# A change to a kernel

A Trainium2 kernel in raw Bass. Each change is traced through the code before it is run; then its result is given, and at the end why.

## The inputs

From the reference program:

~~~python
kernel_name = 'mk_prb_d2_jaxref_r8_7fa0b8'
~~~

The reference program's inputs, by name, type and shape:

~~~text
L0_attn_x: float32 [8, 512, 128]
L0_attn_Wk: float32 [128, 128]
L0_attn_Wq: float32 [128, 128]
L0_attn_Wv: float32 [128, 128]
L0_attn_Wo: float32 [128, 128]
L0_attn_bo: float32 [128]
L0_attn_kln_w: float32 [8]
L0_attn_kln_b: float32 [8]
L0_attn_qln_w: float32 [8]
L0_attn_qln_b: float32 [8]
L0_ffn_norm_gamma: float32 [128]
L0_ffn_slot_norm_gamma: float32 [128]
L0_ffn_slot_embeds: float32 [8, 64, 128]
L0_ffn_w1: float32 [8, 128, 512]
L0_ffn_b1: float32 [8, 512]
L0_ffn_w2: float32 [8, 512, 128]
L0_ffn_b2: float32 [8, 128]
L1_attn_w_q12: float32 [128, 256]
L1_attn_w_k12: float32 [128, 256]
L1_attn_w_v: float32 [128, 128]
L1_attn_lambda_q1: float32 [128]
L1_attn_lambda_k1: float32 [128]
L1_attn_lambda_q2: float32 [128]
L1_attn_lambda_k2: float32 [128]
L1_ffn_ln1_weight: float32 [128]
L1_ffn_ln1_bias: float32 [128]
L1_ffn_ln2_weight: float32 [128]
L1_ffn_ln2_bias: float32 [128]
L1_ffn_qkv_weight: float32 [256, 128]
L1_ffn_proj_weight: float32 [128, 128]
L1_ffn_router_weight: float32 [128, 8]
L1_ffn_moe_w1: float32 [8, 128, 512]
L1_ffn_moe_w2: float32 [8, 512, 128]
~~~

## The kernel

This version passes the check below. Parts that the changes do not touch are left out, as marked.

~~~python
from contextlib import ExitStack
import concourse.bass as bass
from concourse import mybir
ALU = mybir.AluOpType
ACT = mybir.ActivationFunctionType
F32 = mybir.dt.float32
F32R = mybir.dt.float32r
BF16 = mybir.dt.bfloat16
I32 = mybir.dt.int32
X = mybir.AxisListType.X
P = 128
B, T, D = 8, 512, 128
NT = T // P
TILES = B * NT
H, HD = 16, 8
# ... lines 16 to 29 left out
        self.eng, self.sem, self.start, self.n, self.it, self.per = eng, sem, 0, 0, 0, 0
# ... lines 31 to 35 left out
    def link(self, ins):
        self.n += 1
        ins.then_inc(self.sem, 1)
        self.eng.wait_ge(self.sem, self.it * self.per + (self.start + self.n))
def at(half, par, per, n):
    return half * (2 * per) + (par * per + n)
G = 4
NG = H // G
PART_AT = ((slice(0, 3), slice(3, 6, 2), 4), (slice(2, 5), slice(1, 6, 4), 0))
MAX_AT = 6 * HD
SL = 32
QL = 64
class Rounds:
    def __init__(self, times, ahead, period, length, streams):
        items, self.early, self.period = [], set(), period
        for time, item in times:
# ... lines 52 to 55 left out
        self.order = [item for _, item in sorted(items)]
        self.streams = {name: [x for x in self.order if belongs(x)] for name, belongs in streams.items()}
    def place(self, stream, it, item):
# ... lines 59 to 63 left out
        item = (kind, g % self.period, i)
# ... lines 65 to 68 left out
    def place_before(self, stream, item, step, first, last=False):
# ... lines 70 to 78 left out
    def value(self, stream, it, item, earlier):
        length = len(self.streams[stream])
        n = self.streams[stream].index(item) + 1 if earlier else self.place(stream, it, item)
        return it * length + ((1 if earlier else 2) * length + n)
class Skip:
    def __init__(self, rounds, eng, sem, stream, times=1):
        self.eng, self.sem, self.names, self.times = eng, sem, rounds.streams[stream], times
        self.early = rounds.early
        self.past(-len(self.names))
    def past(self, given):
# ... lines 89 to 91 left out
        if n > given:
            if given > 0:
                self.eng.wait_ge(self.sem, self.times * (len(self.names) + given))
            self.eng.sem_inc(self.sem, self.times * (n - given))
    def after(self, item):
        self.past(self.names.index(item) + 1)
AHEAD = 16.5
PG = 2 * NG
# ... lines 100 to 104 left out
def item_times():
    for g in range(PG):
        for kind, times in OF_GROUP.items():
            for i, time in enumerate(times):
                yield 8 * g + time, (kind, g, i)
        if g % NG == NG - 1:
            for kind, time in OF_LAST_GROUP.items():
                yield 8 * g + time, (kind, g, 0)
    for b in range(PG // NG):
        for kind, times in OF_BATCH.items():
            for n, time in enumerate(times):
                yield 8 * NG * b + time, (kind, b, n)
B_ROUNDS = Rounds(item_times(), AHEAD, PG, 8 * PG, {
    "q": lambda x: x[0] == "q", "k": lambda x: x[0] == "k", "unit": lambda x: x[0] in "qk",
    "m": lambda x: x[0] == "m", "pv": lambda x: x[0] == "pv", "ot": lambda x: x[0] == "pv" and x[2] == NT - 1,
    "rows": lambda x: x[0] == "q" and x[2] == 7, "misc": lambda x: x[0] in "KQZOAW",
# ... lines 121 to 126 stand in the diff
    for b in range(2):
        t0 = 8 * b
        yield t0 - 4.0, ("g", b, 0)
# ... lines 130 to 136 left out
C_ROUNDS = Rounds(c_item_times(), 3.45, 2, 16, {
# ... lines 138 to 198 left out
class Plan:
    def __init__(self, times, streams):
        times = list(times)
        self.order = [item for _, item in sorted(times)]
        self.act_order = [item for _, item in sorted((time + EXP_LATER * (item[0] == "s"), item) for time, item in times)]
        self.streams = {name: [x for x in self.order if x[0] in kinds] for name, kinds in streams.items()}
# ... lines 205 to 218 left out
G_ROUNDS = Rounds(g_item_times(), 0, 2, 12, {
    "t": lambda x: x[0] == "t", "h": lambda x: x[0] == "h", "y": lambda x: x[0] == "y"})
def build(nc, x_in, wqkv_in, wo_in, bo_in, qlnw_in, qlnb_in, klnw_in, klnb_in, gam_in, sgam_in, slots_in,
# ... lines 222 to 224 left out
    with ctx:
        def sb(name, shape, dt=F32, at=None):
            return (at or ctx).enter_context(nc.sbuf_tensor(name, shape, dt))
        def sem(name):
            return ctx.enter_context(nc.semaphore(name))
        pair01 = [ctx.enter_context(nc.psum_tensor(f"banks{i}", [P, 2, 512], F32)) for i in range(4)]
        bank = [pair01[i // 2][:, i % 2, :] for i in range(8)]
# ... lines 232 to 268 left out
        C = lambda name, shape, dt=F32: sb("C_" + name, shape, dt, at=memC)
# ... lines 270 to 288 left out
        csum, crs = C("csum", [P, TILES + 2 * NT]), C("crs", [P, TILES])
        eo = C("eo", [P, B, 4, D])
        cst = C("cst", [P, 2, 4, T])
# ... lines 292 to 296 left out
        C_tp, C_ta, C_td = sem("C_turned_in_psum"), sem("C_turned_act"), sem("C_turned_dve")
        C_lg, C_mx, C_ex, C_sc = sem("C_logits"), sem("C_max"), sem("C_exp"), sem("C_scaled")
        C_sp, C_ss2 = sem("C_slots_psum"), sem("C_slots_sbuf")
# ... lines 300 to 303 left out
        C_pp, C_ps = sem("C_pair_psum"), sem("C_pair_sbuf")
        C_st, C_op, C_os = [sem("C_staged_even"), sem("C_staged_odd")], sem("C_out_psum"), sem("C_out_sbuf")
# ... lines 306 to 313 left out
        ln8 = Bm("ln8", [P, 4, HD])
        n1 = Bm("n1", [P, NT, D])
        qs, ks = Bm("qs", [P, 2, NT, H * QL], BF16), Bm("ks", [P, 2, NT, H * QL], BF16)
        vp = Bm("vp", [P, 2, NT, H * SL])
        kp = Bm("kp", [P, NG, 2, 2, T], BF16)
        kt_ = Bm("kt", [P, 2, 2, T], BF16)
        qt1, qt2 = Bm("qt1", [P, 2, 2, T], BF16), Bm("qt2", [P, 2, 2, T], BF16)
        mneg = Bm("mneg", [P, 2, NT, G])
        pt = Bm("pt", [P, G, NT * (NT + 1) // 2 * P])
        ot = Bm("ot", [P, 2, T])
# ... lines 324 to 330 stand in the diff
        B_s1, B_mx, B_m = sem("B_scores_q"), sem("B_max"), sem("B_max_in_q")
        B_s2, B_ex = sem("B_scores_k"), sem("B_exp")
        B_md, B_pv, B_ot = sem("B_masked"), sem("B_pv"), sem("B_o_in_sbuf")
        B_end = sem("B_over")
        memB.close()
        comb_dram = nc.dram_tensor("comb_dram", (B, P, 4 * T), F32, kind="Internal").ap()
        memQ.close()
        memD = ctx.enter_context(ExitStack())
        Dm = lambda name, shape, dt=F32, at=memD: sb("D_" + name, shape, dt, at=at)
# ... lines 340 to 430 left out
        def _(sp):
# ... lines 432 to 435 left out
            sp.dma_start(bo[:], bo_in.partition_broadcast(P)).then_inc(s_w, 16)
            sp.dma_start(b1[:], b1_in).then_inc(s_w, 16)
            sp.dma_start(b2[:], b2_in).then_inc(s_w, 16)
            def expert_weights(pr, par):
                sp.dma_start(w1[:, par, :], w1_in[bass.ds(pr * (2 * P) + par * P, P), :]).then_inc(C_w[par], 16)
# ... lines 441 to 444 left out
            with sp.Fori(0, B // 2) as hb:
                for par in range(2):
                    sp.wait_ge(C_ta, C_ROUNDS.passed("ta", hb, False, "u", par, 3))
                    sp.dma_start(comb_dram[bass.ds(hb * 2 + par, 1)].squeeze(0),
                                 comb[:, par, :, :].rearrange("p m n -> p (m n)")).then_inc(C_cw[par], 16)
            with sp.Fori(1, EXP // 2) as pr:
                for par in range(2):
                    sp.wait_ge(C_ep, at(pr, par, 1, 0))
# ... lines 453 to 470 stand in the diff
                        rows = slice(QL * r, QL * r + QL)
                        sp.dma_start(kp[rows, g % NG, :, r, :], kt_[rows, g % 2]).then_inc(B_kp[g % NG], 16)
# ... lines 473 to 475 left out
            with sp.Fori(0, B // 2 - 1) as it:
# ... lines 477 to 480 left out
            sp.sem_inc(B_end, 1)
# ... lines 482 to 487 left out
            for n in range(4):
                sp.dma_start(lam[:, n, :], lams_in[n, :].partition_broadcast(P)).then_inc(D_in, 16)
# ... lines 490 to 499 left out
            def load_weights(pr, par):
                sp.dma_start(gw1[:, par, :], mw1_in[bass.ds(pr * (2 * P) + par * P, P), :]).then_inc(G_w[par], 16)
# ... lines 502 to 511 left out
            sp.sem_inc(G_zf, 2)
            with sp.Fori(1, EXP // 2) as pr:
                for par in range(2):
                    sp.wait_ge(G_tp, G_ROUNDS.passed("t", pr - 1, False, "t", par, 2))
                    sp.wait_ge(G_id, at(pr, par, 1, 0) - 1)
# ... lines 517 to 520 left out
                    sp.sem_inc(G_zf, 1)
            sp.wait_ge(G_x[0], 16 * (EXP // 2))
            sp.sem_inc(G_x[0], 16)
            sp.wait_ge(G_w[0], 32 * (EXP // 2))
            sp.sem_inc(G_w[0], 32)
            with sp.Fori(0, B) as b:
                sp.wait_ge(G_xr, b + 1)
                sp.dma_start(out[bass.ds(b * T, T), :].rearrange("(i p) d -> p i d", p=P),
                             x[:, bass.ds(b * NT, NT), :]).then_inc(s_out, 16)
            sp.wait_ge(s_out, 16 * B)
        @block.gpsimd
        def _(pool):
# ... lines 533 to 540 left out
                            pattern=[[-1, P]], channel_multiplier=1).then_inc(s_const, 1)
            for n in range(TILES):
                pool.wait_ge(A_qs, n + 1)
# ... lines 544 to 550 stand in the diff
            own.link(g.tensor_copy(identb[:], ident[:]))
            own.link(g.memset(mask_q[:], 0.0))
            own.link(g.affine_select(out=mask_q[:], in_=mask_q[:], compare_op=ALU.is_ge, fill=NEG, base=0,
                                     pattern=[[-1, P]], channel_multiplier=1))
            g.memset(qs[:], 0.0)
# ... lines 556 to 563 stand in the diff
                own.link(g.tensor_scalar(lnw[:, n].rearrange("p (h c) -> p h c", c=HD), ln8[:, n:n + 1, :].broadcast_to([P, H, HD]),
                                         float(HD) ** -0.5 if n == 0 else 1.0, 0.0, ALU.mult, ALU.add))
                own.link(g.tensor_scalar(lnb[:, n].rearrange("p (h c) -> p h c", c=HD), ln8[:, 2 + n:3 + n, :].broadcast_to([P, H, HD]),
                                         float(HD) ** -0.5 if n == 0 else 1.0, 0.0, ALU.mult, ALU.add))
            pool.wait_ge(B_const, 1)
            def pool_round(it, first, last=False):
                skips = Skip(B_ROUNDS, pool, B_md, "m") if first else None
                def masked(item):
                    _, g_, kt = item
                    pool.wait_ge(B_ex, B_ROUNDS.passed("k", it, item in EARLY, "k", g_, 2 * kt + 1))
                    pool.sem_inc(turns, 1)
# ... lines 575 to 577 left out
                def normed(item, n, padded, ready):
                    _, b, step = item
                    ahead = item in EARLY
                    i0 = (it + ahead) * (2 * NT) + b * NT
                    dst = padded[:, b].rearrange("p t (h s) -> p (t h) s", s=QL)
                    if step == 0:
                        pool.wait_ge(B_mf, B_ROUNDS.passed("misc", it, ahead, "KZ"[1 - n], NG * b + NG - 1 - PG, 0))
                        pool.sem_inc(turns, 1)
# ... lines 586 to 591 left out
                    elif step < 3:
                        pool.sem_inc(turns, 1)
                        own.link(g.tensor_tensor(n1[:], n1[:], (lnw, lnb)[step - 1][:, n].unsqueeze(1)
                                                 .broadcast_to([P, NT, D]), (ALU.mult, ALU.add)[step - 1]))
                    else:
                        pool.sem_inc(turns, 1)
                        flat = n1[:].rearrange("p t (h c) -> p (t h) c", c=HD)
                        parts = dst[:, :, 0:6 * HD].rearrange("p h (a c) -> p h a c", c=HD)
                        if step == 3 or step == 5:
                            at_ = PART_AT[n][(step - 3) // 2]
                            own.link(g.tensor_copy(parts[:, :, at_], flat.unsqueeze(2).broadcast_to(
                                [P, NT * H, len(range(6)[at_]), HD])))
                        elif step == 4:
                            own.link(g.tensor_tensor(flat, flat, parts[:, :, 2], ALU.subtract))
# ... lines 606 to 616 stand in the diff
                            skips.after(item)
                    elif kind == "nk":
                        normed(item, 1, ks, B_ks)
                    elif kind == "nq":
                        normed(item, 0, qs, B_qs)
                    elif kind == "nv":
                        pool.wait_ge(B_pv, B_ROUNDS.passed("pv", it, ahead, "pv", NG * b + NG - 1 - PG, NT - 1))
                        pool.sem_inc(turns, 1)
                        i0 = (it + ahead) * (2 * NT) + b * NT
                        for t in range(NT):
                            ins = g.tensor_copy(vp[:, b, t, :].rearrange("p (h s) -> p h s", s=SL)[:, :, 0:HD],
# ... lines 628 to 630 left out
                    else:
                        if first:
                            pool.wait_ge(C_os, NT * (b + 1) + 4)
                        xb = x[:, bass.ds((it + ahead) * (2 * NT) + b * NT, NT), :]
                        g.tensor_tensor(xb, xb, bo[:].unsqueeze(1).broadcast_to([P, NT, D]), ALU.add).then_inc(B_bo, 1)
# ... lines 636 to 641 left out
            pool.sem_inc(B_end, 1)
# ... lines 643 to 648 left out
            g.tensor_scalar(wqk[:, 0:2 * D], wqk[:, 0:2 * D], DSCALE, 0.0, ALU.mult, ALU.add).then_inc(D_wq, 1)
# ... lines 650 to 659 left out
            def group_products(k, n):
# ... lines 661 to 671 left out
                g.tensor_tensor(prod[:, off:off + w].rearrange("p (t g c) -> p t g c", t=s_ + 1, g=2),
                                qv.broadcast_to([P, s_ + 1, 2, 64]), kv.broadcast_to([P, s_ + 1, 2, 64]),
                                ALU.mult).then_inc(D_ps, 1)
# ... lines 675 to 678 left out
            def group_values(k, n):
# ... lines 680 to 688 left out
                for gg in range(2):
                    g.tensor_tensor(
# ... lines 691 to 693 left out
                        vv.rearrange("p s j (k c) -> p (j k) c s", c=HD), ALU.mult).then_inc(D_pv, 1)
# ... lines 695 to 745 left out
        def _(dve):
# ... lines 747 to 807 left out
            def dve_round_c(it, first):
                skips = {"g": Skip(C_ROUNDS, dve, C_xg, "g"), "l": Skip(C_ROUNDS, dve, C_mx, "l"),
                         "c": Skip(C_ROUNDS, dve, C_sc, "c"), "u": Skip(C_ROUNDS, dve, C_td, "td")} if first else None
                for item in C_ROUNDS.order:
                    kind, b, u = item
                    ahead = item in C_ROUNDS.early
                    if first and not ahead:
                        continue
                    def wait(sem_, stream, *what):
                        dve.wait_ge(sem_, C_ROUNDS.passed(stream, it, ahead, *what))
                    if kind == "g":
# ... lines 819 to 826 left out
                        dve.sem_inc(C_xg, 1)
# ... lines 828 to 836 left out
                    elif kind == "u" and u >= 4:
# ... lines 838 to 840 left out
                        v.tensor_copy(disp[:, :, (u - 4) * P:(u - 3) * P],
                                      bank[C_TURN_BANKS[C_ROUNDS.streams["turn"].index(item) % 3]][:].rearrange(
                                          "p (t n) -> p t n", t=NT)).then_inc(C_td, 1)
# ... lines 844 to 852 left out
            v.reciprocal(crs[:], csum[:, 0:TILES]).then_inc(C_crs, 1)
            v.reciprocal(rst8[:], rst8[:]).then_inc(A_done, 1)
            dve.wait_ge(s_w, 16 * 4)
            dve.sem_inc(C_pp, 2)
            with dve.Fori(0, EXP // 2) as pr:
                for par in range(2):
                    dve.wait_ge(C_ep, at(pr, par, 1, 1) + 1)
                    if par == 0:
                        dve.wait_ge(C_pp, pr * 2 + 2)
                    v.tensor_scalar(pair[:, :, par * SLOTS:(par + 1) * SLOTS],
# ... lines 863 to 876 stand in the diff
                    _, g, i = item
                    qt, hp = divmod(i, 2)
                    dve.wait_ge(B_s1, B_ROUNDS.passed("q", it, item in EARLY, "q", g, i))
                    v.tensor_reduce(mneg[:, g % 2, qt, 2 * hp:2 * hp + 2], banks2[pair_of_banks(item)][:, :, 0:(qt + 1) * P],
                                    X, ALU.max, negate=True).then_inc(B_mx, 1)
                def max_rows(item):
                    _, g, i = item
                    dve.wait_ge(B_mx, B_ROUNDS.passed("q", it, item in EARLY, "q", g, i))
# ... lines 885 to 888 left out
                def normalise(g):
                    dve.wait_ge(B_mf, B_ROUNDS.passed("misc", it, False, "O", g, 0))
                    o = bank[6][:].rearrange("p (t h s) -> p t h s", t=NT, h=G)
                    own.link(v.reciprocal(orc[:], o[:, :, :, HD]))
                    if g % NG == 0:
                        dve.wait_ge(B_mf, B_ROUNDS.passed("misc", it, False, "A", g - 1, 0))
# ... lines 895 to 898 left out
                    dve.sem_inc(B_me, 1)
                def residual(g):
                    dve.wait_ge(B_mf, B_ROUNDS.passed("misc", it, False, "W", g, 0))
                    dve.wait_ge(B_bo, at(it, g // NG, 1, 1))
                    xb = x[:, bass.ds(it * (2 * NT) + (g // NG) * NT, NT), :].rearrange("p t d -> p (t d)")
                    own.link(v.tensor_tensor(xb, bank[6][:], xb, ALU.add))
                    dve.sem_inc(B_me, 1)
                    i0 = it * (2 * NT) + (g // NG) * NT
                    for t in range(NT):
                        ins = v.bn_stats(bn6[:, t, :], x[:, bass.ds(i0 + t, 1), :].squeeze(1))
                    own.link(ins)
                    dve.sem_inc(turns, 1)
                    for t in range(NT):
# ... lines 912 to 922 stand in the diff
                        if i == 7:
                            max_rows(item)
# ... lines 925 to 931 left out
            with dve.Fori(0, B // 2 - 1) as it:
# ... lines 933 to 936 left out
            dve.sem_inc(B_end, 1)
# ... lines 938 to 942 left out
            v.tensor_tensor(var2[:], var2[:], st[:, 0:TILES, 1], ALU.mult).then_inc(D_var, 1)
# ... lines 944 to 947 left out
            def norm_rows(q):
# ... lines 949 to 952 left out
                if q >= 2:
                    dve.wait_ge(D_mf, D_PLAN.nth("misc", "L", q - 2, 0))
# ... lines 955 to 972 left out
            def difference(b, t):
# ... lines 974 to 980 left out
                v.scalar_tensor_tensor(out=pr_[:, u, :], in0=pr_[:, u + 1, :], scalar=dco[:, t % 2:t % 2 + 1],
                                       in1=pr_[:, u, :], op0=ALU.mult, op1=ALU.add).then_inc(D_df, 1)
            def outputs(b):
                dve.wait_ge(D_wf, D_PLAN.nth("w", "w", b, NT - 1))
                v.tensor_tensor(od[:, b * NT:(b + 1) * NT, :], bank[0][:].rearrange("p (t d) -> p t d", d=D),
                                dinv[:, b % 2, :, 0:1].broadcast_to([P, NT, D]), ALU.mult).then_inc(D_oe, 1)
            def group_scores(k, n):
# ... lines 988 to 993 left out
                v.tensor_reduce(sc[:, par, n, :, 0:s_ + 1].rearrange("p h t -> p t h"),
                                prod[:, off:off + (s_ + 1) * P].rearrange("p (t h c) -> p t h c", h=H, c=HD),
                                X, ALU.add).then_inc(D_sr, 1)
# ... lines 997 to 1003 left out
            def group_outputs(k, n):
# ... lines 1005 to 1007 left out
                v.tensor_reduce(gun[:, n, :], prodv[:, off:off + (s_ + 1) * P].rearrange("p (c t) -> p c t", c=P),
                                X, ALU.add).then_inc(D_gr, 1)
# ... lines 1010 to 1048 left out
            def choose(hq):
                h, tiles = hq % 2, slice(hq * 2 * NT, (hq + 1) * 2 * NT)
# ... lines 1051 to 1060 left out
            def place_rows(hq):
                h, tiles = hq % 2, slice(hq * 2 * NT, (hq + 1) * 2 * NT)
# ... lines 1063 to 1126 left out
            def dve_round_g(it, first):
                skips = {"t": Skip(G_ROUNDS, dve, G_ts, "t"), "y": Skip(G_ROUNDS, dve, G_ys, "y")} if first else None
                for item in G_ROUNDS.order:
# ... lines 1130 to 1132 left out
                    ahead = item in G_ROUNDS.early
# ... lines 1134 to 1163 left out
            with dve.Fori(0, B // 2) as hb:
                own.loop(hb, 2 * 2)
                for par in range(2):
                    dve.wait_ge(G_bk[par], hb * 32 + 32)
                    for k in range(2):
                        for t in range(NT):
                            i = hb * (2 * NT) + (par * NT + t)
                            xi = x[:, bass.ds(i, 1), :].squeeze(1)
# ... lines 1172 to 1174 left out
                    dve.sem_inc(G_bu, 1)
                    dve.sem_inc(G_xr, 1)
            own.end_loop(B // 2)
        @block.scalar
        def _(act):
# ... lines 1180 to 1182 left out
            act.dma_start(gam[:], gam_in.partition_broadcast(P)).then_inc(C_in, 16)
            act.dma_start(sgam[:], sgam_in.partition_broadcast(P)).then_inc(C_in, 16)
            act.dma_start(se[:], slots_in.rearrange("(i p) d -> p i d", p=P)).then_inc(C_in, 16)
            act.wait_ge(s_const, 2)
            def turned(pair):
# ... lines 1188 to 1218 left out
            a.activation(rst8[:], rst8[:], ACT.Sqrt, bias=eps[:, 0:1], scale=1.0 / HD).then_inc(A_sd, 1)
            for par in range(2):
                act.sem_inc(C_cw[par], 16)
            def act_round_c(it, first):
                skips = {"l": Skip(C_ROUNDS, act, C_ex, "l"), "s": Skip(C_ROUNDS, act, C_ss2, "s"),
                         "ta": Skip(C_ROUNDS, act, C_ta, "ta")} if first else None
                for item in C_ROUNDS.order:
                    kind, b, u = item
                    ahead = item in C_ROUNDS.early
                    if kind in "gc" or (kind == "u" and u >= 4) or (first and not ahead):
                        continue
                    def wait(sem_, stream, *what):
                        act.wait_ge(sem_, C_ROUNDS.passed(stream, it, ahead, *what))
                    if kind in "xu":
                        wait(C_tp, "turn", kind, b, u)
                        src = bank[C_TURN_BANKS[C_ROUNDS.streams["turn"].index(item) % 3]][:]
                        if kind == "x":
                            a.copy(xgT[:, b, :], src).then_inc(C_ta, 1)
                        else:
                            if u == 0:
                                act.wait_ge(C_cw[b], it * 16 + 16 * (1 + ahead))
                            a.copy(comb[:, b, :, u * P:(u + 1) * P], src.rearrange("p (m n) -> p m n", m=4)
                                   ).then_inc(C_ta, 1)
                    elif kind == "l":
                        wait(C_mx, "l", "l", b, u)
                        wait(C_tp, "turn", "u", b - (u < 4), (u - 4) % 8)
                        acc = csum[:, bass.ds((it + ahead) * (2 * NT) + b * NT + u, 1)] if u < 4 else esum[:, u % 4:u % 4 + 1]
                        a.activation(ec[:, u % 4, :], bank[2 + u % 4][:], ACT.Exp, bias=nmax[:, u % 4:u % 4 + 1],
                                     accum_out=acc).then_inc(C_ex, 1)
                    else:
                        wait(C_sp, "s", "s", b, 0)
                        a.copy(slotsT[:, bass.ds(it * 2 + b, 1), :].squeeze(1), bank[6][:]).then_inc(C_ss2, 1)
                    if first:
                        skips["ta" if kind in "xu" else kind].after(item)
# ... lines 1253 to 1258 stand in the diff
                for par in range(2):
                    act.wait_ge(C_ep, at(pr, par, 1, 1))
                    for j in range(NJ):
                        act.wait_ge(C_hp, at(pr, par, NJ, j + 1))
                        a.activation(hT[:, j, :], bank[j][:], ACT.Gelu,
                                     bias=b1[:, bass.ds(pr * (2 * NJ) + (par * NJ + j), 1)]).then_inc(C_hs, 1)
                for q in range(2):
                    act.wait_ge(C_pp, pr * 2 + (q + 1) + 2)
# ... lines 1267 to 1274 stand in the diff
                    kind, g, _ = item
                    act.wait_ge(B_mf, B_ROUNDS.passed("misc", it, item in EARLY, kind, g, 0))
                    if kind == "K":
                        act.wait_ge(B_kp[(g - 2) % NG], 32 * B_ROUNDS.passed(f"K{(g - 2) % NG}", it, item in EARLY, "K", g - 2, 0))
                    a.copy(dst, bank[6][:] if kind == "A" else bank[6][:].bitcast(BF16)).then_inc(B_me, 1)
                def expo(item):
                    _, g, i = item
                    kt, hp = divmod(i, 2)
                    act.wait_ge(B_s2, B_ROUNDS.passed("k", it, item in EARLY, "k", g, i))
                    act.wait_ge(B_pv, B_ROUNDS.passed("pv", it, item in EARLY, "pv", g - 1, kt))
                    w = T - kt * P
                    a.activation(pt[:, 2 * hp:2 * hp + 2, PT_AT[kt]:PT_AT[kt] + w], banks2[pair_of_banks(item)][:, :, 0:w],
                                 ACT.Exp).then_inc(B_ex, 1)
                def out_T(item):
# ... lines 1289 to 1299 stand in the diff
                    elif kind == "pv" and i == NT - 1:
                        out_T(item)
                        if first:
                            skips["ot"].after(item)
                    elif kind in ("K", "Q", "Z", "A"):
                        turned(item, {"K": kt_[:, g % 2].rearrange("p a t -> p (a t)"), "Q": qt1[:, g % 2].rearrange("p a t -> p (a t)"),
# ... lines 1306 to 1312 stand in the diff
            act_round(B // 2 - 1, False, True)
            act.sem_inc(B_end, 1)
            act.wait_ge(B_end, 5)
# ... lines 1316 to 1320 left out
            def turned(item):
                kind, a_, m = item
                n = D_PLAN.nth("misc", *item)
                src = misc_bank(n)
                act.wait_ge(D_mf, n)
                if kind == "L":
                    if a_ >= 2:
                        act.wait_ge(D_mf, D_PLAN.nth("misc", "Q", a_ - 2, 1))
# ... lines 1329 to 1338 left out
                elif kind == "A":
                    if a_ >= 2:
                        act.wait_ge(D_mf, D_PLAN.nth("misc", "H", a_ - 2, 0))
                    ins = a.copy(aoT[:, a_ % 2, :], src)
                else:
                    if a_ >= 2:
                        act.wait_ge(D_mf, D_PLAN.nth("misc", "R", a_ // 2 - 1, 0))
# ... lines 1346 to 1379 left out
            for item in D_PLAN.act_order:
# ... lines 1381 to 1392 left out
                elif kind == "ge":
                    act.wait_ge(D_sub, a_ + 1)
                    a.activation(gex[:, a_ % 2], sc[:, a_ % 2], ACT.Exp, scale=float(HD) ** -0.5).then_inc(D_se, 1)
# ... lines 1396 to 1431 left out
        def _(pe):
            t_ = nc.tensor
# ... lines 1434 to 1464 left out
            def pe_round_c(it, first):
                skips = {"turn": Skip(C_ROUNDS, pe, C_tp, "turn"), "l": Skip(C_ROUNDS, pe, C_lg, "l"),
                         "s": Skip(C_ROUNDS, pe, C_sp, "s")} if first else None
                for item in C_ROUNDS.order:
                    kind, b, u = item
                    ahead = item in C_ROUNDS.early
                    if kind in "gc" or (first and not ahead):
                        continue
                    def wait(sem_, stream, *what):
                        pe.wait_ge(sem_, C_ROUNDS.passed(stream, it, ahead, *what))
                    if kind in "xu":
                        before, earlier = C_ROUNDS.place_before("turn", item, 3, first)
                        if before:
                            by_act = before in C_ROUNDS.streams["ta"]
                            pe.wait_ge(C_ta if by_act else C_td,
# ... lines 1480 to 1493 left out
                    elif kind == "l":
                        before, earlier = C_ROUNDS.place_before("l", item, 4, first)
                        if before:
                            pe.wait_ge(C_ex, C_ROUNDS.value("l", it, before, earlier))
                        if u == 0:
                            wait(C_ta, "ta", "x", b, 0)
                        k = (u % 4) * P
                        left, right = (xgT[:, b, k:k + P], snT[:]) if u < 4 else (snT[:, k:k + P], xgT[:, b, :])
                        t_.matmul(bank[2 + u % 4][:], left, right, start=True, stop=True).then_inc(C_lg, 1)
                    else:
                        wait(C_td, "td", "u", b, 7)
                        wait(C_ss2, "s", "s", b - 1, 0)
# ... lines 1506 to 1513 left out
            pe.wait_ge(C_ss2, 2 * (B // 2 + 2))
            pe.wait_ge(C_ex, 16 * (B // 2 + 2))
            pe.wait_ge(C_ta, 10 * (B // 2 + 2))
            pe.sem_inc(C_hs, 4)
            pe.sem_inc(C_es, 2)
            pe.sem_inc(C_ps, 2)
            with pe.Fori(0, EXP // 2) as pr:
                for par in range(2):
                    e = pr * (2 * SLOTS) + par * SLOTS
                    pe.wait_ge(C_w[par], pr * 32 + 32)
                    for j in range(NJ):
                        pe.wait_ge(C_hs, at(pr, par, NJ, j + 1))
                        t_.matmul(bank[j][:], w1[:, par, j * P:(j + 1) * P], slotsT[:, :, bass.ds(e, SLOTS)],
                                  start=True, stop=True).then_inc(C_hp, 1)
                    pe.wait_ge(C_es, at(pr, par, 1, 1))
                    for j in range(NJ):
                        pe.wait_ge(C_hs, at(pr, par, NJ, j + 1) + 4)
                        ins = t_.matmul(bank[4 + par][:], w2[:, par, j, :], hT[:, j, :], start=(j == 0),
# ... lines 1532 to 1534 left out
                for bb in range(B):
                    if bb % 4 == 0:
                        pe.wait_ge(C_ps, pr * 2 + (bb // 4 + 1))
                    ins = t_.transpose(bank[6 + bb // 4][:, (bb % 4) * P:(bb % 4 + 1) * P], pair[:, bb, :], ident[:])
                    if bb % 4 == 3:
                        ins.then_inc(C_pp, 1)
            skips = {n: Skip(B_ROUNDS, pe, s_, n) for n, s_ in (("q", B_s1), ("k", B_s2), ("pv", B_pv), ("misc", B_mf))}
# ... lines 1542 to 1562 stand in the diff
                    return pair_of_banks(item)
                def scores_q(item):
                    _, g, i = item
                    qt, hp = divmod(i, 2)
                    ring = free_banks(item)
                    if i == 0:
                        pe.wait_ge(B_me, B_ROUNDS.passed("misc", it, item in EARLY, "Q", g, 0))
                        pe.wait_ge(B_kp[g % NG], 32 * B_ROUNDS.passed(f"K{g % NG}", it, item in EARLY, "K", g, 0))
                    for h in range(2):
                        dst = banks2[ring][:, h, 0:(qt + 1) * P]
                        t_.matmul(dst, qt1[:, g % 2, hp, qt * P:(qt + 1) * P], kp[:, g % NG, hp, h, 0:(qt + 1) * P],
# ... lines 1574 to 1577 left out
                def scores_k(item):
                    _, g, i = item
                    kt, hp = divmod(i, 2)
                    ring = free_banks(item)
                    if i == 0:
                        pe.wait_ge(B_me, B_ROUNDS.passed("misc", it, item in EARLY, "Z", g, 0))
# ... lines 1584 to 1588 left out
                def weigh_values(item):
                    _, g, kt = item
                    pe.wait_ge(B_md, B_ROUNDS.passed("m", it, item in EARLY, "m", g, kt))
                    if kt == 0:
                        if g % NG == 0:
                            pe.wait_ge(B_v, batches(item))
                        pe.wait_ge(B_ot, B_ROUNDS.passed("ot", it, item in EARLY, "pv", g - 1, NT - 1))
                    for r in range(G):
                        h = G * (g % NG) + r
                        ins = t_.matmul(bank[7][SL * r:SL * r + SL, kt * P:T],
                                        vp[:, g // NG, kt, SL * h:SL * h + SL],
                                        pt[:, r, PT_AT[kt]:PT_AT[kt] + T - kt * P], start=(kt == 0), stop=(kt == NT - 1))
                    ins.then_inc(B_pv, 1)
# ... lines 1602 to 1607 stand in the diff
                        if kind == "Z":
                            pe.wait_ge(B_m, B_ROUNDS.passed("rows", it, item in EARLY, "q", g, 7))
                        elif g % NG == 0:
                            pe.wait_ge(B_ks if kind == "K" else B_qs, batches(item))
                        src, halves = ks if kind == "K" else qs, bank[6][:].bitcast(BF16)
                        for hp in range(2):
                            c0 = ((g % NG) * 2 + hp) * P
                            for t in range(NT):
                                k = (hp * NT + t) * P
                                ins = t_.transpose(halves[:, k:k + P], src[:, g // NG, t, c0:c0 + P], identb[:])
                        ins.then_inc(B_mf, 1)
                        return
                    if kind == "O":
                        pe.wait_ge(B_ot, B_ROUNDS.passed("ot", it, item in EARLY, "pv", g, NT - 1))
# ... lines 1622 to 1624 left out
                    for t in range(NT):
                        dst = bank[6][:, t * P:(t + 1) * P]
                        if kind == "W":
                            ins = t_.matmul(dst, aT[:, t * P:(t + 1) * P], wo[:], start=True, stop=True)
# ... lines 1629 to 1639 stand in the diff
                    elif kind == "k":
                        scores_k(item)
                    elif kind == "pv":
# ... lines 1643 to 1645 left out
                    if first:
                        skips["misc" if kind in "KQZOAW" else kind].after(item)
            pe.wait_ge(B_const, 1)
# ... lines 1649 to 1652 left out
            pe.sem_inc(B_end, 1)
# ... lines 1654 to 1710 left out
            def scores(b, u):
# ... lines 1712 to 1748 left out
            def pe_round_g(it, first):
# ... lines 1750 to 1753 left out
                for item in G_ROUNDS.order:
                    kind, e, c = item
                    ahead = item in G_ROUNDS.early
# ... lines 1757 to 1760 left out
                    if kind == "t":
                        if c == 0:
                            pe.wait_ge(G_x[e], it * 16 + 16 * (1 + ahead))
                        before, earlier = G_ROUNDS.place_before("t", item, 2, first)
# ... lines 1765 to 1832 left out
~~~

## The check

Each version is built for the chip and then run in the instruction-level simulator with its race detector on. The run must end, and the outputs must be finite and agree with the reference within bounds. A version can fail by a data race, a semaphore race, a deadlock, NaN or inf, wrong values, a read of memory that it has not written, or a refusal by the build. The simulator fills memory that was never written with NaN and refuses most reads of bytes that still belong to an earlier tile.

## Change 1, to the kernel above

~~~diff
--- before.py
+++ after.py
@@ -121,6 +121,26 @@
     "K0": lambda x: x[0] == "K" and x[1] % NG == 0, "K1": lambda x: x[0] == "K" and x[1] % NG == 1,
     "K2": lambda x: x[0] == "K" and x[1] % NG == 2, "K3": lambda x: x[0] == "K" and x[1] % NG == 3})
 EARLY = B_ROUNDS.early
+OUT_FROM, OUT_STEP = -8.6, 0.61
+def first_round():
+    times = [(time, item) for time, item in item_times() if time < AHEAD]
+    times += [(OUT_FROM + OUT_STEP * n, ("out", n // NT, n % NT)) for n in range(TILES)]
+    return [item for _, item in sorted(times)]
+FIRST_ROUND = first_round()
+def out_banks():
+    banks, n, scores = [], 0, False
+    for kind, _, _ in FIRST_ROUND:
+        scores = scores or kind == "q"
+        if kind == "out":
+            banks.append(7 - n % 2 if scores else n % 4)
+            n += 1
+    return banks
+OUT_BANK = out_banks()
+OUT_FIRST = sum(bank_ < 4 for bank_ in OUT_BANK)
+def b_items(first, last):
+    if first:
+        return FIRST_ROUND
+    return [item for item in B_ROUNDS.order if not (last and item in EARLY)]
 def pair_of_banks(unit):
     return B_ROUNDS.streams["unit"].index(unit) % 3
 def c_item_times():
@@ -324,7 +344,7 @@
         orc = Bm("orc", [P, NT, G])
         atok = Bm("atok", [P, NT, D])
         aT = Bm("aT", [P, T])
-        B_in, B_const = sem("B_ln_in"), sem("B_constants")
+        B_in, B_const, B_kz = sem("B_ln_in"), sem("B_constants"), sem("B_kp_zero")
         B_ks, B_qs, B_v, B_bo = sem("B_k_split"), sem("B_q_split"), sem("B_v_padded"), sem("B_bo_added")
         B_mf, B_me = sem("B_misc_full"), sem("B_misc_empty")
         B_kp = [sem(f"B_kp{i}") for i in range(NG)]
@@ -453,18 +473,20 @@
                     expert_weights(pr, par)
             for par in range(2):
                 sp.wait_ge(C_cw[par], 16 * (B // 2) + 16)
-            sp.sem_inc(C_op, 2 * NT)
-            with sp.Fori(0, B // 2) as hb:
-                for par in range(2):
-                    sp.wait_ge(C_op, at(hb, par, NT, NT))
-                    sp.dma_start(cst[:, par, :, :].rearrange("p m n -> p (m n)"),
-                                 comb_dram[bass.ds(hb * 2 + par, 1)].squeeze(0)).then_inc(C_st[par], 16)
-            sp.wait_ge(B_const, 1)
+            def stage_comb(b):
+                if b >= 2:
+                    sp.wait_ge(C_op, NT * (b - 1))
+                sp.dma_start(cst[:, b % 2, :, :].rearrange("p m n -> p (m n)"), comb_dram[b]).then_inc(C_st[b % 2], 16)
+            for b in range(2):
+                stage_comb(b)
+            sp.wait_ge(B_kz, 1)
             def spread_keys(it, first, last=False):
                 skips = [Skip(B_ROUNDS, sp, B_kp[g], f"K{g}", 32) for g in range(NG)] if first else None
-                for item in B_ROUNDS.streams["misc"]:
-                    kind, g, _ = item
-                    if kind != "K" or (first and item not in EARLY) or (last and item in EARLY):
+                for item in b_items(first, last):
+                    kind, g, n = item
+                    if kind == "out" and n == NT - 1 and g + 2 < B:
+                        stage_comb(g + 2)
+                    if kind != "K":
                         continue
                     sp.wait_ge(B_me, B_ROUNDS.passed("misc", it, item in EARLY, kind, g, 0))
                     for r in range(2):
@@ -544,7 +566,9 @@
                 if n >= 4:
                     pool.wait_ge(A_ss, n - 3)
                 g.tensor_tensor(sqA[:, n % 4, :], qkv[:, n, 0:2 * D], qkv[:, n, 0:2 * D], ALU.mult).then_inc(A_sq, 1)
-            pool.wait_ge(C_ps, 8 + 2)
+            pool.wait_ge(C_ss2, 2 * (B // 2 + 2))
+            pool.wait_ge(C_ta, 10 * (B // 2 + 2))
+            pool.wait_ge(C_td, 8 * (B // 2 + 2))
             pool.wait_ge(s_w, 16 * 4)
             for par in range(2):
                 pool.wait_ge(C_cw[par], 16 * (B // 2) + 16)
@@ -556,8 +580,7 @@
             own.link(g.memset(ks[:], 0.0))
             own.link(g.memset(vp[:], 0.0))
             g.memset(ks[:].rearrange("p a t (h s) -> p (a t h) s", s=QL)[:, :, MAX_AT:MAX_AT + 2], 1.0)
-            own.link(g.memset(vp[:].rearrange("p a t (h s) -> p (a t h) s", s=SL)[:, :, HD:HD + 1], 1.0))
-            g.memset(kp[:], 0.0).then_inc(B_const, 1)
+            g.memset(vp[:].rearrange("p a t (h s) -> p (a t h) s", s=SL)[:, :, HD:HD + 1], 1.0).then_inc(B_const, 1)
             pool.wait_ge(B_in, 16 * 4)
             pool.wait_ge(A_done, 1)
             for n in range(2):
@@ -606,11 +629,14 @@
                         else:
                             g.tensor_tensor(parts[:, :, PART_AT[n][2]], flat, parts[:, :, 5], ALU.subtract).then_inc(ready, 1)
                             pool.wait_ge(ready, it * 2 + (2 * ahead + b + 1))
-                for item in B_ROUNDS.order:
+                for item in b_items(first, last):
                     kind, b, n = item
                     ahead = item in EARLY
-                    if kind not in ("m", "nk", "nq", "nv", "nb") or (first and not ahead) or (last and ahead):
+                    if kind not in ("m", "nk", "nq", "nv", "nb"):
                         continue
+                    if first and kind == "nb":
+                        pool.wait_ge(C_ps, 8 + 2)
+                        g.memset(kp[:], 0.0).then_inc(B_kz, 1)
                     if kind == "m":
                         masked(item)
                         if first:
@@ -863,14 +889,11 @@
                                     bank[4 + par][:].rearrange("p (b s) -> p b s", b=B),
                                     b2[:, bass.ds(pr * 2 + par, 1)], None, ALU.add).then_inc(C_es, 1)
             dve.wait_ge(C_crs, 1)
-            with dve.Fori(0, B // 2) as hb:
-                for par in range(2):
-                    for t in range(NT):
-                        i = hb * (2 * NT) + (par * NT + t)
-                        xi = x[:, bass.ds(i, 1), :].squeeze(1)
-                        dve.wait_ge(C_op, at(hb, par, NT, t + 1) + 2 * NT)
-                        v.scalar_tensor_tensor(out=xi, in0=bank[t][:, 0:D], scalar=crs[:, bass.ds(i, 1)], in1=xi,
-                                               op0=ALU.mult, op1=ALU.add).then_inc(C_os, 1)
+            def add_experts(b, t):
+                i = b * NT + t
+                dve.wait_ge(C_op, i + 1)
+                v.scalar_tensor_tensor(out=x[:, i, :], in0=bank[OUT_BANK[i]][:, 0:D], scalar=crs[:, i:i + 1], in1=x[:, i, :],
+                                       op0=ALU.mult, op1=ALU.add).then_inc(C_os, 1)
             def dve_round(it, first, last=False):
                 skips = {"q": Skip(B_ROUNDS, dve, B_mx, "q"), "rows": Skip(B_ROUNDS, dve, B_m, "rows")} if first else None
                 def max_q(item):
@@ -912,11 +935,11 @@
                         ins = v.bn_aggr(mv[:, t, :], bn6[:, t, :])
                     own.link(ins)
                     own.link(v.tensor_copy(st[:, bass.ds(i0, NT), :], mv[:]))
-                for item in B_ROUNDS.order:
+                for item in b_items(first, last):
                     kind, g, i = item
-                    if (first and item not in EARLY) or (last and item in EARLY):
-                        continue
-                    if kind == "q":
+                    if kind == "out":
+                        add_experts(g, i)
+                    elif kind == "q":
                         max_q(item)
                         if first:
                             skips["q"].after(item)
@@ -1253,6 +1276,8 @@
             act_round_c(-1, True)
             with act.Fori(0, B // 2) as it:
                 act_round_c(it, False)
+            for n, w in enumerate((qlnw_in, klnw_in, qlnb_in, klnb_in)):
+                act.dma_start(ln8[:, n, :], w.partition_broadcast(P)).then_inc(B_in, 16)
             act.wait_ge(s_w, 16 * 4)
             act.sem_inc(C_ep, 1)
             with act.Fori(0, EXP // 2) as pr:
@@ -1267,8 +1292,6 @@
                     a.copy(eo[:, 4 * q:4 * q + 4, bass.ds(pr, 1), :].squeeze(2),
                            bank[6 + q][:].rearrange("p (b d) -> p b d", b=4)).then_inc(C_ps, 1)
             act.wait_ge(C_ps, 8 + 2)
-            for n, w in enumerate((qlnw_in, klnw_in, qlnb_in, klnb_in)):
-                act.dma_start(ln8[:, n, :], w.partition_broadcast(P)).then_inc(B_in, 16)
             def act_round(it, first, last=False):
                 skips = {n: Skip(B_ROUNDS, act, s_, n) for n, s_ in (("k", B_ex), ("ot", B_ot), ("misc", B_me))} if first else None
                 def turned(item, dst):
@@ -1289,11 +1312,11 @@
                     _, g, kt = item
                     act.wait_ge(B_pv, B_ROUNDS.passed("pv", it, item in EARLY, "pv", g, kt))
                     a.copy(ot[:, g % 2, :], bank[7][:]).then_inc(B_ot, 1)
-                for item in B_ROUNDS.order:
+                for item in b_items(first, last):
                     kind, g, i = item
-                    if (first and item not in EARLY) or (last and item in EARLY):
-                        continue
                     if kind == "k":
+                        if first and g == 0 and i == 0:
+                            act.wait_ge(C_os, TILES + 4)
                         expo(item)
                         if first:
                             skips["k"].after(item)
@@ -1306,7 +1329,6 @@
                                       "Z": qt2[:, g % 2].rearrange("p a t -> p (a t)"), "A": aT[:]}[kind])
                         if first:
                             skips["misc"].after(item)
-            act.wait_ge(C_os, TILES + 4)
             act_round(-1, True)
             with act.Fori(0, B // 2 - 1) as it:
                 act_round(it, False)
@@ -1542,21 +1564,28 @@
             pe.wait_ge(C_ps, 8 + 2)
             pe.wait_ge(s_w, 16 * 4)
             pe.sem_inc(C_os, 4)
-            with pe.Fori(0, B // 2) as hb:
-                for par in range(2):
-                    pe.wait_ge(C_st[par], hb * 16 + 16)
-                    for t in range(NT):
-                        pe.wait_ge(C_os, at(hb, par, NT, t + 1))
-                        for m in range(4):
-                            ins = t_.matmul(bank[t][:, 0:D], cst[:, par, m, t * P:(t + 1) * P],
-                                            eo[:, bass.ds(hb * 2 + par, 1), m, :].squeeze(1), start=(m == 0),
-                                            stop=(m == 3))
-                        ins.then_inc(C_op, 1)
+            def sum_experts(b, t):
+                if t == 0:
+                    pe.wait_ge(C_st[b % 2], 16 * (b // 2) + 16)
+                n = b * NT + t
+                same = [i for i in range(n) if OUT_BANK[i] == OUT_BANK[n]]
+                if same:
+                    pe.wait_ge(C_os, same[-1] + 5)
+                if OUT_BANK[n] == 6:
+                    place = FIRST_ROUND.index(("out", b, t))
+                    turned = [x for x in FIRST_ROUND[:place] if x[0] in "KQZ"]
+                    pe.wait_ge(B_me, B_ROUNDS.value("misc", -1, turned[-1], False))
+                for m in range(4):
+                    ins = t_.matmul(bank[OUT_BANK[n]][:, 0:D], cst[:, b % 2, m, t * P:(t + 1) * P], eo[:, b, m, :],
+                                    start=(m == 0), stop=(m == 3))
+                ins.then_inc(C_op, 1)
             def pe_round(it, first, last=False):
                 def batches(item):
                     return it * 2 + (2 * (item in EARLY) + item[1] // NG + 1)
                 def free_banks(item):
                     before, earlier = B_ROUNDS.place_before("unit", item, 3, first, last)
+                    if first and not before:
+                        pe.wait_ge(C_os, OUT_FIRST + 4)
                     if before:
                         pe.wait_ge(B_mx if before[0] == "q" else B_ex,
                                    B_ROUNDS.value(before[0], it, before, earlier))
@@ -1602,6 +1631,11 @@
                 def through_bank_6(item):
                     kind, g, _ = item
                     before, earlier = B_ROUNDS.place_before("misc", item, 1, first, last)
+                    if first:
+                        tiles = [NT * b + t for what, b, t in FIRST_ROUND[:FIRST_ROUND.index(item)] if what == "out"]
+                        shared = [n for n in tiles if OUT_BANK[n] == 6]
+                        if shared:
+                            pe.wait_ge(C_os, shared[-1] + 5)
                     if before:
                         pe.wait_ge(B_me, B_ROUNDS.value("misc", it, before, earlier))
                     if kind in "KQZ":
@@ -1629,11 +1663,12 @@
                         else:
                             ins = t_.transpose(dst, blocks[t], ident[:])
                     ins.then_inc(B_mf, 1)
-                for item in B_ROUNDS.order:
+                for item in b_items(first, last):
                     kind, g, i = item
-                    if (first and item not in EARLY) or (last and item in EARLY):
+                    if kind in ("m", "nk", "nq", "nv", "nb"):
                         continue
-                    if kind in ("m", "nk", "nq", "nv", "nb"):
+                    if kind == "out":
+                        sum_experts(g, i)
                         continue
                     if kind == "q":
                         scores_q(item)
~~~

### Trace

**Step 1, the hunks.**
- 121: adds `FIRST_ROUND`, `OUT_BANK`, `OUT_FIRST`, `b_items`. Output tiles of the expert phase become items, at -8.6 + 0.61n.
- 324: new semaphore `B_kz`.
- 453: sync engine; the `cst` loop becomes `stage_comb`, the `C_op` preset of 8 goes, and key spreading follows `b_items` behind `B_kz`.
- 544, 556: Pool; `C_ps` gives way to `C_ss2`, `C_ta`, `C_td`; the `kp` memset leaves.
- 606: Pool; `kp` memset at `nb` in the first round.
- 863, 912: Vector; the output loop becomes `add_experts`.
- 1253 to 1306: Scalar; `ln8` DMAs earlier, `C_os` wait moved to the first `k`.
- 1542 to 1629: PE; `sum_experts`, plus `C_os` waits in `free_banks` and `through_bank_6`.

**Step 2, counts on C_op and C_os.** Tile n = 4b+t increments `C_op` once. Vector waits `i + 1`: 1 for tile 0, 17 for tile 16, 32 for tile 31. The removed preset of 8 and the removed `+ 2 * NT` match. `C_os` starts at 4 from `pe.sem_inc(C_os, 4)`, so tile n finished means n+5. `same[-1] + 5` therefore waits for exactly the previous user of the bank. Tile 4 in bank 0 waits 5, if scores have not begun.

**Step 3, staging cst.** `stage_comb(0)` and `(1)` fill halves 0 and 1, after both `C_cw` waits. For b = 2 the wait is `C_op >= 4`, meaning tiles 0 to 3 have been multiplied; for b = 7 it is 24, meaning tiles through batch 5. PE waits `16 * (b // 2) + 16` on the parity semaphore: 16, 16, 32, 32, up to 64. Each DMA on a parity follows the consumption of its predecessor, so no two share the count in flight. The trigger is `n == NT - 1 and g + 2 < B`, giving b = 2 to 7. Complete and safe.

**Step 4, score banks.** Outputs before the first `q` use banks 0 to 3; later ones use 7 and 6. Score units use pairs 0 to 2, banks 0 to 5. Can a first unit overwrite an output that Vector still reads? The first three units have no predecessor and take `pe.wait_ge(C_os, OUT_FIRST + 4)`, covering all outputs placed in banks 0 to 3. Later units follow readers of these units. Vector itself runs the same list, so it reaches those outputs before the first `q`. No cycle there.

**Step 5, bank 6.** An output in bank 6 waits for `B_me` at the last K, Q or Z before it, so Scalar has read the transposed data. `turned` is non-empty because bank 6 is chosen only after a `q`, which needs K and Q. The string test `x[0] in "KQZ"` is false for "out" and "nk". In the other direction, `through_bank_6` waits `shared[-1] + 5`. The Trainium skill's PSUM page asks for guarding by bank and quadrant, since two engines in one bank at once is an error even at other addresses; both directions are guarded. Could an O, A or W stand before such an output? Those need `pv`, treated next.

**Step 6, bank 7.** `weigh_values` has no new `C_os` wait. Is bank 7 still being read by Vector? It waits `B_md`, which Pool gives after `B_ex`, which Scalar gives after `act.wait_ge(C_os, TILES + 4)` = 36 at `g == 0 and i == 0`. All 32 tiles are then read. Closed through the chain. The same line keeps `pt` from being written while `eo` and `cst` are in use.

**Step 7, does that wait deadlock?** PE follows `FIRST_ROUND`. The last output is at -8.6 + 0.61*31 = 10.31. If the third unit after the first `k` came before it, PE would wait for `B_ex` while Scalar waits for 36. The first `k` follows Z, which waits for the eighth `q` row maximum. With eight units of each kind per 8-unit group, a first `k` beyond about 8 is plausible, and two further units are allowed. The times in `OF_GROUP` are left out; this stays undecided.

**Step 8, B_kz.** The sync engine waits `B_kz` before staging batch 2 and before any spread. Pool gives it at `nb`, before the `C_os` wait of that item. Pool's earlier items `nk` and `nq` rest on `B_in`, `A_done` and preset skips, not on outputs. An `m` before `nb` would close a cycle, and a second early `nb` would clear `kp` again. Batch 1 items carry +32, so a second early one needs a time below -15.5. `OF_BATCH` is left out; nothing printed shows either case. PE reads `kp` only after `B_kp`, which follows `B_kz`, so zeros precede keys.

**Step 9, removed own links and constants.** The ones in `vp` now end with `B_const`, and `pool.wait_ge(B_const, 1)` stands before the round. The earlier memsets of `vp` and `ks` are linked. PE also waits `B_const` before its round. No unwritten read arises.

**Step 10, reused memory.** `qs`, `ks` and `vp` are now written while experts run. The new waits prove slots and both turn streams finished: 2*6, 10*6, 8*6. They do not name `C_ex` (96), and `ln8` is written with no further wait on PE or Vector after Scalar's earlier ones. Does any of this share bytes with `ec`, the weights, `hT` or `eo`? The C allocations before `csum` are left out. `eo` and `cst` are allocated late in C, and `qs` to `kp` early in B, with `pt` later. That order agrees with the three staged waits: C results for the splits, `C_ps` for `kp`, all `C_os` for `pt`. No printed line shows an overlap.

**Step 11, x.** Pool's early `nb` waits `NT * (b + 1) + 4` = 8 for batch 0, so tiles 0 to 3 are final. Later `nb` items come after Pool's early `m`, if there is one, hence after 36. Residuals wait `B_bo`.

**Step 12, weighing.** Every printed count and bank handover agrees. What remains is hidden: item times (deadlock) and SBUF placement (race). The riskiest new access is the first `pv` write into bank 7, closed by `act.wait_ge(C_os, TILES + 4)`. The forecast is a pass, with a race on reused SBUF as the main alternative.

Verdict before the run: it passes the check (chance of passing: 64 in 100).

### Result

The version passed the check. It also gave the right result on a Trainium2 chip.

## Why change 1 passed

A near version failed with a data race:

~~~text
PsumBankConflict: PSUM bank conflict (core 0): DVE READ(banks3) and the earlier PE WRITE(banks3) both use PSUM bank 7, partitions 0-31, and nothing orders them: the earlier instruction is PE instruction #586 and engine DVE is only synchronized with PE instructions through #577.
Prior Instruction I-7253 :  PE Matmult wait:S[C_out_sbuf]>=4 out=[dt.float32@banks3_set+896:[[1024, 128], [1, 128]]] in=[dt.float32@C_eo_set:[[4096, 128], [1, 128]], dt.float32@C_cst_set+384:[[4096, 128], [1, 128]]] start_tensor_calc=True stop_tensor_calc=False tile_size=(128, 128) tile_position=(0, 0) 
[cut]
~~~

From that version to this one (the hunks that bear on the fault; 2 others are left out):

~~~diff
--- before.py
+++ after.py
@@ -128,4 +128,14 @@
     return [item for _, item in sorted(times)]
 FIRST_ROUND = first_round()
+def out_banks():
+    banks, n, scores = [], 0, False
+    for kind, _, _ in FIRST_ROUND:
+        scores = scores or kind == "q"
+        if kind == "out":
+            banks.append(7 - n % 2 if scores else n % 4)
+            n += 1
+    return banks
+OUT_BANK = out_banks()
+OUT_FIRST = sum(bank_ < 4 for bank_ in OUT_BANK)
 def b_items(first, last):
     if first:
@@ -883,5 +893,5 @@
                 i = b * NT + t
                 dve.wait_ge(C_op, i + 1)
-                v.scalar_tensor_tensor(out=x[:, i, :], in0=bank[7][:, t * P:(t + 1) * P], scalar=crs[:, i:i + 1], in1=x[:, i, :],
+                v.scalar_tensor_tensor(out=x[:, i, :], in0=bank[OUT_BANK[i]][:, 0:D], scalar=crs[:, i:i + 1], in1=x[:, i, :],
                                        op0=ALU.mult, op1=ALU.add).then_inc(C_os, 1)
             def dve_round(it, first, last=False):
@@ -1558,7 +1568,14 @@
                 if t == 0:
                     pe.wait_ge(C_st[b % 2], 16 * (b // 2) + 16)
-                pe.wait_ge(C_os, b * NT + t + 1)
+                n = b * NT + t
+                same = [i for i in range(n) if OUT_BANK[i] == OUT_BANK[n]]
+                if same:
+                    pe.wait_ge(C_os, same[-1] + 5)
+                if OUT_BANK[n] == 6:
+                    place = FIRST_ROUND.index(("out", b, t))
+                    turned = [x for x in FIRST_ROUND[:place] if x[0] in "KQZ"]
+                    pe.wait_ge(B_me, B_ROUNDS.value("misc", -1, turned[-1], False))
                 for m in range(4):
-                    ins = t_.matmul(bank[7][:, t * P:(t + 1) * P], cst[:, b % 2, m, t * P:(t + 1) * P], eo[:, b, m, :],
+                    ins = t_.matmul(bank[OUT_BANK[n]][:, 0:D], cst[:, b % 2, m, t * P:(t + 1) * P], eo[:, b, m, :],
                                     start=(m == 0), stop=(m == 3))
                 ins.then_inc(C_op, 1)
~~~

The most fragile place is reuse of an output bank between PE and Vector. The near version put all four tiles of a batch in bank 7, at columns `t * P`, and waited `pe.wait_ge(C_os, b * NT + t + 1)`. With the preset of 4, finishing tile m gives `C_os` = m + 5, so tile n waited only for tile n - 4. That protects the same columns, not the bank.

The message shows this: the PE matmul carries `C_out_sbuf >= 4` and output `+896` = 512 + 384, so it is tile 3, t = 3. Vector was synchronized only through PE #577. At four matmuls a tile, the read is likely that of tile 0, with #586 opening tile 3.

Here neighbouring tiles take different banks, four in turn before the first `q` and 7 and 6 afterwards. `pe.wait_ge(C_os, same[-1] + 5)` holds PE until the bank's previous tile has been read. `free_banks` and `through_bank_6` add the waits for the banks shared with scores and transposes.

The deciding rule is that two engines may not touch one PSUM bank in the same quadrant at once, even at disjoint columns. It comes from the skill's PSUM page, and the message agrees.

The trace in hindsight. Step 2 decided it: `same[-1] + 5` waits for the bank's previous tile, and step 5 applies the bank rule to bank 6. Step 7 is too narrow. While Scalar stands at `C_os` 36 it also turns no later K, Q or Z, so PE could block on `B_me`, not only on a score unit's `B_ex`. Steps 7 and 8 rested on the left-out `OF_GROUP` and `OF_BATCH`, steps 10 and 11 on unseen allocations and order. The simulator pass settles the deadlock doubts of 7 and 8 and shows no race on reused SBUF in this build; the correct chip run agrees for that run.

To carry over. When output tiles are moved into other PSUM banks or into columns of one bank, check for each reuse that the semaphore value means the last read anywhere in that bank and quadrant is finished, after subtracting presets, and not just the last read of the same columns.
